# A change to a kernel

A Trainium2 kernel in raw Bass. Each change is traced through the code before it is run; then its result is given, and at the end why.

## The inputs

The reference program's inputs, by name, type and shape:

~~~text
dense_ctx: float32 [512, 16]
ids: int32 [512, 50]
tbl_0: float32 [1250, 300]
tbl_1: float32 [12500, 300]
tbl_2: float32 [1250, 300]
tbl_3: float32 [1250, 300]
tbl_4: float32 [1000, 300]
tbl_5: float32 [1000, 300]
tbl_6: float32 [1250, 300]
tbl_7: float32 [12500, 300]
tbl_8: float32 [12500, 300]
tbl_9: float32 [1250, 300]
tbl_10: float32 [1000, 300]
tbl_11: float32 [1250, 300]
tbl_12: float32 [12500, 300]
tbl_13: float32 [1000, 300]
tbl_14: float32 [1250, 300]
tbl_15: float32 [1250, 300]
tbl_16: float32 [1250, 300]
tbl_17: float32 [1250, 300]
tbl_18: float32 [1250, 300]
tbl_19: float32 [12500, 300]
tbl_20: float32 [1000, 300]
tbl_21: float32 [1000, 300]
tbl_22: float32 [1250, 300]
tbl_23: float32 [1250, 300]
tbl_24: float32 [1000, 300]
tbl_25: float32 [1000, 300]
tbl_26: float32 [1250, 300]
tbl_27: float32 [12500, 300]
tbl_28: float32 [1250, 300]
tbl_29: float32 [1000, 300]
tbl_30: float32 [1000, 300]
tbl_31: float32 [1000, 300]
tbl_32: float32 [1000, 300]
tbl_33: float32 [1000, 300]
tbl_34: float32 [1250, 300]
tbl_35: float32 [1000, 300]
tbl_36: float32 [1000, 300]
tbl_37: float32 [1250, 300]
tbl_38: float32 [1000, 300]
tbl_39: float32 [1250, 300]
tbl_40: float32 [1000, 300]
tbl_41: float32 [1000, 300]
tbl_42: float32 [1000, 300]
tbl_43: float32 [1250, 300]
tbl_44: float32 [1250, 300]
tbl_45: float32 [1250, 300]
tbl_46: float32 [1000, 300]
tbl_47: float32 [1000, 300]
tbl_48: float32 [1000, 300]
tbl_49: float32 [1000, 300]
r_label_embedding: float32 [512, 200, 300]
W_top1: float32 [216, 512]
b_top1: float32 [512]
W_top2: float32 [512, 256]
b_top2: float32 [256]
W_top3: float32 [256, 1]
L0_rec_w1: float32 [300, 8]
L0_rec_b1: float32 [8]
L0_rec_w2: float32 [8, 1]
L0_rec_w3: float32 [300, 8]
L0_rec_b3: float32 [8]
L0_rec_w4: float32 [8, 1]
L0_rec_w5: float32 [600, 300]
L0_rec_b5: float32 [300]
L0_rec_w6: float32 [300, 300]
L0_rec_b6: float32 [300]
L0_rec_w7: float32 [44850, 300]
L0_rec_b7: float32 [300]
L0_rec_w8: float32 [600, 300]
L0_rec_b8: float32 [300]
L0_rec_v: float32 [300, 4]
~~~

## The kernel

This version passes the check below. Lines that stand in the diff are not repeated here, as marked.

~~~python
from contextlib import ExitStack
import numpy as np
# ... lines 3 to 8 stand in the diff
AX = mybir.AxisListType
P = 128
B, F, E, K = 512, 50, 300, 200
T = 8
C = 4
BT = B // P
EC, ECH = 3, E // 3
CTX, H1, H2 = 16, 512, 256
KZ = K // 2
PAD = float(np.float32(-2 ** 32 + 1))
PAIRS = E * (E - 1) // 2
DG, TP = 5, 125
TR = DG * E // TP
ROUNDS = -(-PAIRS // (DG * E))
LAST = PAIRS - (ROUNDS - 1) * DG * E
# ... lines 24 to 39 stand in the diff
    return i, (i + d) % E, q < PAIRS
def build(nc, a, out):
    with ExitStack() as ctx:
        def sb(name, shape, dt=F32):
            return ctx.enter_context(nc.sbuf_tensor(name, shape, dt))
        def pb(name, shape):
# ... lines 46 to 78 stand in the diff
        ones = sb("ones", [1, P])
        z = sb("z", [P, K])
        o8 = sb("o8", [P, E])
        ids = sb("ids", [P, BT, F], I32)
        sa = sb("sa", [P, 2, F])
        es = sb("es", [P, 2, F])
        pr = sb("pr", [P, 2, 2, F])
        absum = sb("absum", [P, F])
        padded = sb("padded", [P, F], I32)
        padrow = sb("padrow", [P, F])
# ... lines 89 to 115 stand in the diff
        s_wsc = sem("score_weights_ready")
        s_g = sem("g_ready")
        s_gp = sem("g_product_ready")
        s_jf = sem("junk_free")
        s_ajf = sem("act_junk_free")
        s_df = sem("diag_free")
        s_sc = sem("scores_ready")
        s_e1 = sem("score_exp_ready")
        s_ab = sem("abs_ready")
        s_ms = sem("mask_steps")
        s_mx = sem("max_ready")
        s_p = sem("softmax_exp_ready")
# ... lines 128 to 141 stand in the diff
        s_o8 = sem("o8_summed")
        s_o8t = sem("o8_taken")
        s_lu = sem("labels_used")
        s_z = sem("z_ready")
        s_zt = sem("z_taken")
        s_ml = sem("tower_products")
        s_mle = sem("tower_evacuated")
        s_out = sem("out_written")
# ... lines 150 to 178 stand in the diff
            sp.dma_start(ctxT, a["ctxT"]).then_inc(s_top, 16)
            sp.dma_start(wt2, a["wt2"].rearrange("(c p) n -> p c n", p=P)).then_inc(s_top, 16)
# ... lines 181 to 196 stand in the diff
        @block.gpsimd
        def _(pool):
            pool.memset(ident[:, :], 0.0).then_inc(s_ident, 1)
            pool.memset(ones[:, :], 1.0).then_inc(s_ident, 1)
            pool.wait_ge(s_ident, 2)
            pool.affine_select(out=ident[:, :], in_=ident[:, :], compare_op=ALU.not_equal, fill=1.0, base=0,
# ... lines 203 to 216 stand in the diff
            dve.wait_ge(s_v, 32)
            dve.tensor_tensor(vi, vi, vj, ALU.mult).then_inc(s_gp, 1)
            dve.wait_ge(s_gp, 1)
            dve.tensor_reduce(g[:, :], vi, AX.X, ALU.add).then_inc(s_g, 1)
            dve.wait_ge(s_wsp, 1)
# ... lines 222 to 239 stand in the diff
                dve.wait_ge(s_e1, 2 * (t + 1))
                for s in range(2):
                    dve.copy_predicated(es[:, s, :], padded[:, :], padrow[:, :]).then_inc(s_ms, 1)
                dve.wait_ge(s_ms, 4 * t + 3)
                dve.tensor_reduce(nmax[:, :], es[:, :, :], AX.X, ALU.max).then_inc(s_ms, 1)
                dve.wait_ge(s_ms, 4 * t + 4)
# ... lines 246 to 309 stand in the diff
                    act.activation(es[:, s, :], sa[:, s, :], ACT.Exp, bias=wsc[:, s, E:E + 1]).then_inc(s_e1, 1)
                act.wait_ge(s_mx, t + 1)
# ... lines 312 to 382 stand in the diff
                    ins = act.activation(h1T[:, m, :], xp[:, 1, m * P:(m + 1) * P], ACT.Relu, bias=bt1[:, m:m + 1])
                ins.then_inc(s_mle, 1)
                act.wait_ge(s_ml, 4 * t + 3)
                for m in range(2):
                    ins = act.activation(h2T[:, m, :], xp[:, 2, m * P:(m + 1) * P], ACT.Relu, bias=bt2[:, m:m + 1])
# ... lines 388 to 393 stand in the diff
                chain(t + 1)
                tower(t)
            tower(BT - 1)
        @block.tensor
        def _(pe):
            pe.wait_ge(s_pre, 32)
            for n in range(2):
                ins = pe.matmul(acc[:, n, 0:E + 1], w12[:, n, :], wsw[:, n, :], start=True, stop=True)
            ins.then_inc(s_wsp, 1)
            pe.wait_ge(s_ident, 3)
            pe.wait_ge(s_wa, 16 * 7)
# ... lines 405 to 500 stand in the diff
                pe.wait_ge(s_ml, 4 * t + 1)
                pe.nop().then_inc(s_zt, 1)
                pe.wait_ge(s_mle, 4 * t + 1)
                pe.wait_ge(s_top, 16 * 7)
                for m in range(4):
                    ms = slice(m * P, (m + 1) * P)
                    for c in range(2):
                        pe.matmul(xp[:, 1, ms], wt1[:, c, ms], zT[:, c, :], start=c == 0, stop=False)
                    ins = pe.matmul(xp[:, 1, ms], wt1c[:, ms], ctxT[:, bass.ds(t * P, P)], start=False, stop=True)
                ins.then_inc(s_ml, 1)
                pe.wait_ge(s_mle, 4 * t + 2)
                for m in range(2):
                    for c in range(4):
                        ins = pe.matmul(xp[:, 2, m * P:(m + 1) * P], wt2[:, c, m * P:(m + 1) * P], h1T[:, c, :],
                                        start=c == 0, stop=c == 3)
                ins.then_inc(s_ml, 1)
                pe.wait_ge(s_mle, 4 * t + 3)
                for c in range(2):
                    ins = pe.matmul(xp[0:1, 0, 0:P], wt3[:, c:c + 1], h2T[:, c, :], start=c == 0, stop=c == 1)
                ins.then_inc(s_ml, 1)
                pe.wait_ge(s_mle, 4 * t + 4)
            chain(0)
            with pe.Fori(0, BT - 1) as t:
                chain(t + 1)
                tower(t)
            tower(BT - 1)
def layout(inputs):
    f = {k: np.ascontiguousarray(v) for k, v in inputs.items()}
    i, j, there = pair_order()
    lo, hi = np.minimum(i, j), np.maximum(i, j)
    row = np.where(there, lo * (2 * E - 1 - lo) // 2 + hi - lo - 1, PAIRS)
    grid = np.full((ROUNDS, TR, P), PAIRS)
# ... lines 533 to 539 stand in the diff
        at[:, :, 0:TP] = np.where(there, n, E).reshape(ROUNDS, TR, TP)
        d[name] = np.ascontiguousarray(v[at.reshape(ROUNDS * TR, P).T])
    d["ids"] = f["ids"]
    d["w13"] = np.stack([np.concatenate([f[f"L0_rec_w{n}"].T, f[f"L0_rec_b{n}"][:, None]], 1) for n in (1, 3)], 1)
    d["w24"] = np.stack([np.repeat(f[f"L0_rec_w{n}"], P, 1) for n in (2, 4)], 1)
    for n in (5, 6, 8):
# ... lines 546 to 552 stand in the diff
    d["bt2"] = np.ascontiguousarray(f["b_top2"].reshape(2, P).T)
    d["ctxT"] = np.ascontiguousarray(f["dense_ctx"].T)
    return {k: np.ascontiguousarray(x) for k, x in d.items()}
def kernel(**inputs):
    import concourse.bacc as bacc
    from concourse.bass_utils import run_bass_kernel_spmd
    nc = bacc.Bacc("TRN2", target_bir_lowering=False, num_devices=1)
    arrays = layout({k: np.asarray(v) for k, v in inputs.items()})
    aps = {k: nc.dram_tensor(f"in_{k}", v.shape, mybir.dt.from_np(v.dtype), kind="ExternalInput").ap()
           for k, v in arrays.items()}
    out = nc.dram_tensor("out_y", (B, 1), F32, kind="ExternalOutput").ap()
    build(nc, aps, out)
    r = run_bass_kernel_spmd(nc, [{f"in_{k}": v for k, v in arrays.items()}], core_ids=[0])
    return r.results[0]["out_y"]
~~~

## The check

Each version is built for the chip and then run in the instruction-level simulator with its race detector on. The run must end, and the outputs must be finite and agree with the reference within bounds. A version can fail by a data race, a semaphore race, a deadlock, NaN or inf, wrong values, a read of memory that it has not written, or a refusal by the build. The simulator fills memory that was never written with NaN and refuses most reads of bytes that still belong to an earlier tile.

## Change 1, to the kernel above

~~~diff
--- before.py
+++ after.py
@@ -3,6 +3,7 @@
 import concourse.bass as bass
 from concourse import mybir
 F32 = mybir.dt.float32
+F32R = mybir.dt.float32r
 I32 = mybir.dt.int32
 ALU = mybir.AluOpType
 ACT = mybir.ActivationFunctionType
@@ -24,16 +25,18 @@
 TLAST = -(-LAST // TP)
 PLAST = LAST - (TLAST - 1) * TP
 HW = E + E // 2
+TH = TR // 2
 GF = 10
 FG = F // GF
-DR = 10
-JR, AJR = 4, 2
+GR = 8
+DR = 5
+JR = 2
 XB = 3
-CR = 4
+CR = 3
 LK = 10
-LR = 10
+LR = 8
 LC = K // LK
-assert TR % XB == 0 and TR % CR == 0 and LC == 2 * LR and LR * LK * E == 2 * F * E
+assert TR % XB == 0 and TR % CR == 0 and (2 * LC) % LR == 0 and LK == GF and GF == 2 * DR and DR * 2 % JR == 0
 def pair_order():
     q = np.arange(ROUNDS * DG * E)
     i, d = q % E, q // E + 1
@@ -46,33 +49,47 @@
             return ctx.enter_context(nc.psum_tensor(name, shape, F32))
         def sem(name):
             return ctx.enter_context(nc.semaphore(name))
-        stream = sb("stream", [P, 2, F * E])
-        x = stream
-        lab = stream[:, :, :].rearrange("p s (r n) -> p (s r) n", r=LR // 2)
-        w7 = sb("w7", [P, 2, TR * E])
-        junk = w7[:, 1, 0:JR * E].rearrange("p (r e) -> p r e", r=JR)
-        ajunk = w7[:, 1, 4 * E:(4 + AJR) * E].rearrange("p (r e) -> p r e", r=AJR)
-        q_sb = w7[:, 1, 6 * E:8 * E].rearrange("p (a e) -> p a e", a=2)
-        qT = w7[0:ECH, 1, 8 * E:8 * E + 2 * EC * P].rearrange("p (c b) -> p c b", c=2 * EC)
+        stream = sb("stream", [P, GR, GF * E])
+        vi, vj = (stream[:, FG, n * ROUNDS * TR * C:(n + 1) * ROUNDS * TR * C]
+                  .rearrange("p (n c) -> p n c", c=C) for n in range(2))
+        raw = sb("raw", [P, 2, TH * E])
+        w7h = sb("w7h", [P, 2, TH * E], F32R)
+        w7l = sb("w7l", [P, 2, TH * E], F32R)
+        q_sb = raw[:, 1, 0:2 * E].rearrange("p (a e) -> p a e", a=2)
+        f6s = q_sb[:, 0, :]
+        qT = raw[0:ECH, 1, 2 * E:2 * E + 2 * EC * P].rearrange("p (c b) -> p c b", c=2 * EC)
+        hT, f6T = qT[:, 0:EC, :], qT[:, EC:2 * EC, :]
+        w12 = raw[0:T, 1, 0:2 * P].rearrange("p (a n) -> p a n", a=2)
+        wsw = raw[0:T, 1, 2 * P:2 * P + 2 * (E + 1)].rearrange("p (a n) -> p a n", a=2)
         cross = sb("cross", [P, BT, DG * E])
         flat = cross[:, :, :].rearrange("p t n -> p (t n)")
-        diag = flat[:, 0:DR * 2 * P].rearrange("p (r a n) -> p r a n", r=DR, a=2)
-        o = DR * 2 * P
-        wsc = flat[:, o:o + 2 * (E + 1)].rearrange("p (a n) -> p a n", a=2)
-        vi, vj = (stream[:, 1, n * ROUNDS * TR * C:(n + 1) * ROUNDS * TR * C]
-                  .rearrange("p (n c) -> p n c", c=C) for n in range(2))
-        wt1 = flat[0:KZ, 0:2 * H1].rearrange("p (c n) -> p c n", c=2)
-        wt1c = flat[0:CTX, 2 * H1:3 * H1]
-        ctxT = flat[0:CTX, 3 * H1:3 * H1 + B]
-        wt2 = flat[:, 4 * H1:4 * H1 + 4 * H2].rearrange("p (c n) -> p c n", c=4)
-        wt3 = flat[:, 4 * H1 + 4 * H2:4 * H1 + 4 * H2 + 2]
-        bt1 = flat[:, 4 * H1 + 4 * H2 + 2:4 * H1 + 4 * H2 + 6]
-        bt2 = flat[:, 4 * H1 + 4 * H2 + 6:4 * H1 + 4 * H2 + 8]
-        crossT = sb("crossT", [P, CR, B])
-        w5 = crossT[0:ECH, :, :].rearrange("p r b -> p (r b)")[:, 0:2 * EC * E].rearrange("p (c e) -> p c e", c=2 * EC)
-        w6 = sb("w6", [ECH, EC, E])
+        taken = [0]
+        def part(n):
+            taken[0] += n
+            assert taken[0] <= BT * DG * E
+            return slice(taken[0] - n, taken[0])
+        diag = flat[:, part(DR * 2 * P)].rearrange("p (r a n) -> p r a n", r=DR, a=2)
+        wsc = flat[:, part(2 * (E + 1))].rearrange("p (a n) -> p a n", a=2)
+        junk = flat[:, part(JR * E)].rearrange("p (r e) -> p r e", r=JR)
+        w5 = flat[0:ECH, part(2 * EC * E)].rearrange("p (c e) -> p c e", c=2 * EC)
+        w6 = flat[0:ECH, part(EC * E)].rearrange("p (c e) -> p c e", c=EC)
+        taken[0] = 0
+        wt1 = flat[0:KZ, part(2 * H1)].rearrange("p (c n) -> p c n", c=2)
+        wt1c = flat[0:CTX, part(H1)]
+        ctxT = flat[0:CTX, part(B)]
+        wt2 = flat[:, part(4 * H2)].rearrange("p (c n) -> p c n", c=4)
+        wt3, bt1, bt2 = flat[:, part(2)], flat[:, part(4)], flat[:, part(2)]
+        f7s = flat[:, part(E)]
+        f7T = flat[0:ECH, part(EC * P)].rearrange("p (c b) -> p c b", c=EC)
+        zT = flat[0:KZ, part(2 * P)].rearrange("p (c b) -> p c b", c=2)
+        h1T = flat[:, part(4 * P)].rearrange("p (c b) -> p c b", c=4)
+        h2T = flat[:, part(2 * P)].rearrange("p (c b) -> p c b", c=2)
+        y_sb = flat[0:1, part(B)]
+        crossTh = sb("crossTh", [P, CR, B], F32R)
+        crossTl = sb("crossTl", [P, CR, B], F32R)
         w8 = sb("w8", [ECH, 2 * EC, E])
         hh = sb("hh", [P, BT, HW])
+        o6 = sb("o6", [P, BT, E])
         g = sb("g", [P, ROUNDS * TR])
         ident = sb("ident", [P, P])
         brow = sb("brow", [1, 4, E])
@@ -89,27 +106,19 @@
         nmax = sb("nmax", [P, 2])
         psum_ = sb("psum_", [P, 2])
         rden = sb("rden", [P, 2, 2])
-        wf = w7[:, 0, :]
-        hcur, f7s, f6s = wf[:, 0:E], wf[:, E:2 * E], wf[:, 2 * E:3 * E]
-        hT, f7T, f6T = (wf[0:ECH, 3 * E + n * EC * P:3 * E + (n + 1) * EC * P]
-                        .rearrange("p (c b) -> p c b", c=EC) for n in range(3))
-        wg = w7[:, 1, :]
-        zT = wg[0:KZ, 0:2 * P].rearrange("p (c b) -> p c b", c=2)
-        h1T = wg[:, 2 * P:6 * P].rearrange("p (c b) -> p c b", c=4)
-        h2T = wg[:, 6 * P:8 * P].rearrange("p (c b) -> p c b", c=2)
-        y_sb = wg[0:1, 8 * P:8 * P + B]
-        w12 = w7[0:T, 1, 6 * E:6 * E + 2 * P].rearrange("p (a n) -> p a n", a=2)
-        wsw = w7[0:T, 1, 6 * E + 2 * P:6 * E + 2 * P + 2 * (E + 1)].rearrange("p (a n) -> p a n", a=2)
         acc = pb("acc", [P, BT, 512])
         xp = pb("xp", [P, XB, 512])
         po8 = pb("po8", [P, 512])
+        ajunk = po8[:, 0:E]
         s_ids = sem("ids_loaded")
         s_pre = sem("pool_weights_loaded")
         s_v = sem("v_loaded")
         s_wa = sem("w5_w6_w8_loaded")
         s_top = sem("top_weights_loaded")
-        s_gat = [[sem(f"gathered_{s}_{n}") for n in range(FG)] for s in range(2)]
-        s_w7 = [sem(f"w7_loaded_{s}") for s in range(2)]
+        s_gat = [sem(f"gathered_{n}") for n in range(GR)]
+        s_raw = [sem(f"w7_loaded_{s}") for s in range(2)]
+        s_wh = sem("w7_high_ready")
+        s_wl = sem("w7_low_ready")
         s_lab = [sem(f"labels_loaded_{s}") for s in range(LR)]
         s_ident = sem("ident_ready")
         s_wsp = sem("score_weights_summed")
@@ -128,14 +137,13 @@
         s_rd = sem("rden_ready")
         s_d = [sem("diag1_ready"), sem("diag2_ready")]
         s_pool = sem("pools_summed")
-        s_qe = sem("q_evacuated")
-        s_qt = sem("q_transposed")
-        s_qte = sem("qT_evacuated")
-        s_h = sem("h_summed")
+        s_te = sem("tail_evacuated")
+        s_tp = sem("tail_products")
         s_he = sem("h_evacuated")
         s_cr = sem("cross_ready")
         s_xt = sem("cross_transposed")
-        s_ce = sem("crossT_ready")
+        s_ch_ = sem("crossT_high_ready")
+        s_cl = sem("crossT_low_ready")
         s_cf = sem("crossT_free")
         s_ch = sem("chain_products")
         s_che = sem("chain_evacuated")
@@ -150,29 +158,34 @@
         block = ctx.enter_context(nc.Block())
         def scored(t):
             return 2 * F * t
+        def group(t, n):
+            n = FG * t + n
+            return n % GR, 16 * GF * (n // GR + 1)
+        STEPS = 7
+        CHUNKS = BT * LC
         @block.sync
         def _(sp):
             sp.dma_start(ids[:, :, :], a["ids"].rearrange("(t p) f -> p t f", p=P)).then_inc(s_ids, 16)
-            sp.dma_start(w12[:, :, :], a["w24"]).then_inc(s_pre, 16)
-            sp.dma_start(wsw[:, :, :], a["w13"]).then_inc(s_pre, 16)
+            sp.dma_start(w12, a["w24"]).then_inc(s_pre, 16)
+            sp.dma_start(wsw, a["w13"]).then_inc(s_pre, 16)
             sp.dma_start(vi, a["vi"]).then_inc(s_v, 16)
             sp.dma_start(vj, a["vj"]).then_inc(s_v, 16)
             sp.dma_start(w5, a["w5"].rearrange("(c p) e -> p c e", p=ECH)).then_inc(s_wa, 16)
-            sp.dma_start(w6[:, :, :], a["w6"].rearrange("(c p) e -> p c e", p=ECH)).then_inc(s_wa, 16)
+            sp.dma_start(w6, a["w6"].rearrange("(c p) e -> p c e", p=ECH)).then_inc(s_wa, 16)
             sp.dma_start(w8[:, :, :], a["w8"].rearrange("(c p) e -> p c e", p=ECH)).then_inc(s_wa, 16)
             for n, name in enumerate(("b5", "b6", "b7", "b8")):
                 sp.dma_start(brow[0:1, n, :], a[name].rearrange("(o e) -> o e", o=1)).then_inc(s_wa, 16)
-            sp.dma_start(w7[:, 0, :], a["w7"][0]).then_inc(s_w7[0], 16)
-            sp.wait_ge(s_he, BT)
-            sp.dma_start(w7[:, 1, :], a["w7"][1]).then_inc(s_w7[1], 16)
-            lab_d = a["lab"].rearrange("(t p) (h s n) -> t h s p n", p=P, h=2, s=LR)
+            sp.dma_start(raw[:, 0, :], a["w7"][0, 0]).then_inc(s_raw[0], 16)
+            sp.wait_ge(s_pool, BT)
             for s in range(LR):
-                sp.dma_start(lab[:, s, :], lab_d[0, 0, s]).then_inc(s_lab[s], 16)
-            with sp.Fori(1, ROUNDS // 2) as r:
+                sp.dma_start(stream[:, s, :], a["lab"][s]).then_inc(s_lab[s], 16)
+            sp.wait_ge(s_te, STEPS * BT)
+            sp.dma_start(raw[:, 1, :], a["w7"][0, 1]).then_inc(s_raw[1], 16)
+            with sp.Fori(1, ROUNDS) as r:
                 for s in range(2):
-                    sp.wait_ge(s_cf, TR * (2 * r + s - 1) + CR)
-                    sp.dma_start(w7[:, s, :], a["w7"][bass.ds(2 * r + s, 1), :, :].rearrange("r p n -> (r p) n"))\
-                      .then_inc(s_w7[s], 16)
+                    sp.wait_ge(s_wl, 2 * r + s - 1)
+                    sp.dma_start(raw[:, s, :], a["w7"][bass.ds(r, 1), s, :, :].rearrange("r p n -> (r p) n"))\
+                      .then_inc(s_raw[s], 16)
             sp.wait_ge(s_xt, TR * (ROUNDS - 1) + TLAST)
             sp.dma_start(wt1, a["wt1"][0:K, :].rearrange("(c p) n -> p c n", p=KZ)).then_inc(s_top, 16)
             sp.dma_start(wt1c, a["wt1"][K:K + CTX, :]).then_inc(s_top, 16)
@@ -181,16 +194,11 @@
             sp.dma_start(wt3, a["wt3"]).then_inc(s_top, 16)
             sp.dma_start(bt1, a["bt1"]).then_inc(s_top, 16)
             sp.dma_start(bt2, a["bt2"]).then_inc(s_top, 16)
-            def load_labels(t, half):
+            with sp.Fori(1, CHUNKS // LR) as r:
                 for s in range(LR):
-                    sp.wait_ge(s_lu, LR * (2 * t + half - 1) + s + 1)
-                    src = lab_d[t, half, s] if isinstance(t, int) else \
-                        lab_d[bass.ds(t, 1), half, s].rearrange("t p n -> (t p) n")
-                    sp.dma_start(lab[:, s, :], src).then_inc(s_lab[s], 16)
-            with sp.Fori(0, BT - 1) as t:
-                load_labels(t, 1)
-                load_labels(t + 1, 0)
-            load_labels(BT - 1, 1)
+                    sp.wait_ge(s_lu, LR * (r - 1) + s + 1)
+                    sp.dma_start(stream[:, s, :], a["lab"][bass.ds(LR * r + s, 1), :, :].rearrange("c p n -> (c p) n"))\
+                      .then_inc(s_lab[s], 16)
             sp.wait_ge(s_mle, 4 * BT)
             sp.dma_start(out.rearrange("b o -> o b"), y_sb).then_inc(s_out, 16)
             sp.wait_ge(s_out, 16)
@@ -203,14 +211,22 @@
                                pattern=[[-1, P]], channel_multiplier=1).then_inc(s_ident, 1)
             pool.wait_ge(s_ids, 16)
             for t in range(BT):
-                if t == 1:
-                    pool.wait_ge(s_g, 1)
                 for f in range(F):
-                    if t >= 2 and f % GF == 0:
-                        pool.wait_ge(s_df, F * (t - 2) + f + GF + DR)
-                    pool.indirect_dma_start(x[:, t % 2, f * E:(f + 1) * E], None, a[f"tbl_{f}"],
-                                            bass.IndirectOffsetOnAxis(ids[:, t, f:f + 1], 0))\
-                        .then_inc(s_gat[t % 2][f // GF], 16)
+                    slot, _ = group(t, f // GF)
+                    if f % GF == 0:
+                        n = FG * t + f // GF
+                        if n == FG:
+                            pool.wait_ge(s_g, 1)
+                        if n >= GR:
+                            pool.wait_ge(s_df, GF * (n - GR + 1) + DR)
+                    at = f % GF * E
+                    pool.indirect_dma_start(stream[:, slot, at:at + E], None, a[f"tbl_{f}"],
+                                            bass.IndirectOffsetOnAxis(ids[:, t, f:f + 1], 0)).then_inc(s_gat[slot], 16)
+            with pool.Fori(0, ROUNDS) as r:
+                for s in range(2):
+                    pool.wait_ge(s_wh, 2 * r + s + 1)
+                    pool.tensor_tensor(w7l[:, s, :], raw[:, s, :], w7h[:, s, :].bitcast(F32), ALU.subtract)\
+                        .then_inc(s_wl, 1)
         @block.vector
         def _(dve):
             dve.memset(padrow[:, :], PAD).then_inc(s_jf, JR)
@@ -222,18 +238,15 @@
             for n in range(2):
                 dve.tensor_copy(wsc[:, n, :], acc[:, n, 0:E + 1]).then_inc(s_wsc, 1)
             dve.wait_ge(s_wsc, 2)
-            def score(t, n, j):
+            def score(t, grp, i, j):
+                slot, _ = group(t, grp)
+                f = DR * i + j
                 for s in range(2):
-                    m = 2 * j + s
-                    dve.wait_ge(s_jf, scored(t) + 2 * (n - j) + m + 1)
-                    dve.scalar_tensor_tensor(junk[:, m % JR, :], x[:, t % 2, bass.ds(n * E, E)], 1.0,
+                    dve.wait_ge(s_jf, scored(t) + 2 * (GF * grp + f) + s + 1)
+                    dve.scalar_tensor_tensor(junk[:, s, :], stream[:, slot, bass.ds(f * E, E)], 1.0,
                                              wsc[:, s, 0:E], ALU.mult, ALU.mult,
-                                             accum_out=sa[:, s, bass.ds(n, 1)]).then_inc(s_jf, 1)
-            def gathered(t):
-                for grp in range(FG):
-                    dve.wait_ge(s_gat[t % 2][grp], 16 * GF * (t // 2 + 1))
+                                             accum_out=sa[:, s, bass.ds(GF * grp + f, 1)]).then_inc(s_jf, 1)
             def softmax(t):
-                dve.wait_ge(s_jf, scored(t + 1) + JR)
                 dve.wait_ge(s_ab, t + 1)
                 dve.tensor_scalar(padded[:, :], absum[:, :], 0.0, None, ALU.is_equal).then_inc(s_ms, 1)
                 dve.wait_ge(s_ms, 4 * t + 1)
@@ -246,64 +259,78 @@
                 dve.tensor_scalar(nmax[:, :], nmax[:, :], -1.0, None, ALU.mult).then_inc(s_mx, 1)
                 dve.wait_ge(s_p, 2 * (t + 1))
                 dve.reciprocal(rden[:, t % 2, :], psum_[:, :]).then_inc(s_rd, 1)
-            gathered(0)
-            with dve.Fori(0, FG) as grp:
-                for j in range(GF):
-                    score(0, GF * grp + j, j)
-            softmax(0)
-            dve.wait_ge(s_ident, 3)
-            for t in range(BT):
-                if t + 1 < BT:
-                    gathered(t + 1)
-                    dve.wait_ge(s_e1, 2 * (t + 1))
-                with dve.Fori(0, FG) as grp:
-                    for j in range(GF):
-                        n = GF * grp + j
-                        dve.wait_ge(s_df, F * t + n + 1)
-                        dve.tensor_scalar(diag[:, j, 0, :], ident[:, :], pr[:, t % 2, 0, bass.ds(n, 1)], None,
-                                          ALU.mult).then_inc(s_d[0], 1)
-                        if t + 1 < BT:
-                            score(t + 1, n, j)
+            for t in range(-1, BT):
+                for grp in range(FG):
+                    if t + 1 < BT:
+                        slot, count = group(t + 1, grp)
+                        dve.wait_ge(s_gat[slot], count)
+                    if t < 0:
+                        with dve.Fori(0, 2) as i:
+                            for j in range(DR):
+                                score(0, grp, i, j)
+                        continue
+                    if t == 0:
+                        dve.wait_ge(s_ident, 3)
+                    with dve.Fori(0, 2) as i:
+                        for j in range(DR):
+                            f = GF * grp + DR * i + j
+                            dve.wait_ge(s_df, F * t + f + 1)
+                            dve.tensor_scalar(diag[:, j, 0, :], ident[:, :], pr[:, t % 2, 0, bass.ds(f, 1)], None,
+                                              ALU.mult).then_inc(s_d[0], 1)
+                            if t + 1 < BT:
+                                score(t + 1, grp, i, j)
                 if t + 1 < BT:
                     softmax(t + 1)
+            def product(r, d):
+                dve.tensor_tensor(cross[:, :, d * E:(d + 1) * E], hh[:, :, 0:E],
+                                  hh[:, :, bass.ds(DG * r + d + 1, E)], ALU.mult).then_inc(s_cr, 1)
+            def low(r, k, rows):
+                n = TR * r + k
+                dve.wait_ge(s_ch_, n + 1)
+                dve.scalar_tensor_tensor(crossTl[0:rows, k % CR, :], xp[0:rows, k % XB, :], g[0:rows, bass.ds(n, 1)],
+                                         crossTh[0:rows, k % CR, :].bitcast(F32), ALU.mult, ALU.subtract)\
+                   .then_inc(s_cl, 1)
+            def round_(r, tiles, rows_last, more):
+                for k in range(tiles):
+                    low(r, k, TP if k + 1 < tiles else rows_last)
+                    for d in range(DG):
+                        if more and k == min((E * (d + 1) - 1) // TP, TR - 1):
+                            dve.wait_ge(s_xt, TR * r + k + 1)
+                            product(r + 1, d)
+            dve.wait_ge(s_tp, (STEPS - 1) * BT)
             dve.wait_ge(s_he, BT)
-            def products(r, after):
-                for d in range(DG):
-                    if after:
-                        last = min((E * (d + 1) - 1) // TP, TR - 1)
-                        dve.wait_ge(s_xt, TR * (r - 1) + last + 1)
-                    dve.tensor_tensor(cross[:, :, d * E:(d + 1) * E], hh[:, :, 0:E],
-                                      hh[:, :, bass.ds(DG * r + d + 1, E)], ALU.mult).then_inc(s_cr, 1)
-            products(0, False)
-            with dve.Fori(1, ROUNDS) as r:
-                products(r, True)
-            with dve.Fori(0, BT) as t:
-                dve.wait_ge(s_o8, t + 1)
-                dve.wait_ge(s_zt, t + 1)
-                dve.tensor_copy(o8[:, :], po8[:, 0:E]).then_inc(s_o8t, 1)
-                dve.wait_ge(s_o8t, t + 1)
-                for c in range(LC):
-                    dve.wait_ge(s_lab[c % LR], 16 * (2 * t + c // LR + 1))
+            for d in range(DG):
+                product(0, d)
+            with dve.Fori(0, ROUNDS - 1) as r:
+                round_(r, TR, TP, True)
+            round_(ROUNDS - 1, TLAST, PLAST, False)
+            with dve.Fori(0, BT // 2) as h:
+                for c in range(2 * LC):
+                    if c % LC == 0:
+                        t = 2 * h + c // LC
+                        dve.wait_ge(s_o8, t + 1)
+                        dve.wait_ge(s_zt, t + 1)
+                        dve.tensor_tensor(o8[:, :], po8[:, 0:E], o6[:, bass.ds(t, 1), :].rearrange("p t e -> p (t e)"),
+                                          ALU.add).then_inc(s_o8t, 1)
+                        dve.wait_ge(s_o8t, t + 1)
+                    dve.wait_ge(s_lab[c % LR], 16 * (2 * LC // LR * h + c // LR + 1))
                     for k in range(LK):
-                        sl = lab[:, c % LR, k * E:(k + 1) * E]
-                        col = c * LK + k
+                        sl = stream[:, c % LR, k * E:(k + 1) * E]
+                        col = c % LC * LK + k
                         ins = dve.tensor_tensor_reduce(sl, sl, o8[:, :], 1.0, 0.0, ALU.mult, ALU.add,
                                                        z[:, col:col + 1])
                     ins.then_inc(s_lu, 1)
-                dve.wait_ge(s_lu, LC * (t + 1))
-                dve.nop().then_inc(s_z, 1)
         @block.scalar
         def _(act):
             act.wait_ge(s_wsc, 2)
-            def absum_of(t, n, j):
-                act.wait_ge(s_ajf, F * t + n + 1)
-                act.activation(ajunk[:, j % AJR, :], x[:, t % 2, bass.ds(n * E, E)], ACT.Abs,
-                               accum_out=absum[:, bass.ds(n, 1)]).then_inc(s_ajf, 1)
-            def gathered(t):
-                for grp in range(FG):
-                    act.wait_ge(s_gat[t % 2][grp], 16 * GF * (t // 2 + 1))
+            def absum_of(t, grp, i, j):
+                slot, _ = group(t, grp)
+                f = DR * i + j
+                act.wait_ge(s_ajf, F * t + GF * grp + f + 1)
+                act.activation(ajunk, stream[:, slot, bass.ds(f * E, E)], ACT.Abs,
+                               accum_out=absum[:, bass.ds(GF * grp + f, 1)]).then_inc(s_ajf, 1)
             def softmax(t):
-                act.wait_ge(s_ajf, F * (t + 1) + AJR)
+                act.wait_ge(s_ajf, F * (t + 1) + 1)
                 act.nop().then_inc(s_ab, 1)
                 act.wait_ge(s_jf, scored(t + 1) + JR)
                 for s in range(2):
@@ -312,71 +339,99 @@
                 for s in range(2):
                     act.activation(pr[:, t % 2, s, :], es[:, s, :], ACT.Exp, bias=nmax[:, s:s + 1],
                                    accum_out=psum_[:, s:s + 1]).then_inc(s_p, 1)
-            def tail(t):
-                act.wait_ge(s_pool, t + 1)
-                act.wait_ge(s_rd, t + 1)
-                for s in range(2):
-                    act.activation(q_sb[:, s, :], acc[:, 2 * (t % 2) + s, 0:E], ACT.Copy,
-                                   scale=rden[:, t % 2, s:s + 1]).then_inc(s_qe, 1)
-                act.wait_ge(s_qt, t + 1)
-                for s in range(2):
-                    act.activation(qT[:, EC * s:EC * (s + 1), :],
-                                   xp[0:ECH, s, 0:EC * P].rearrange("p (c b) -> p c b", c=EC), ACT.Copy)\
-                       .then_inc(s_qte, 1)
-                act.wait_ge(s_h, t + 1)
-                act.activation(hh[:, t, 0:E], xp[:, 2, 0:E], ACT.Copy)
-                act.activation(hh[:, t, E:HW], xp[:, 2, 0:HW - E], ACT.Copy).then_inc(s_he, 1)
-            gathered(0)
-            with act.Fori(0, FG) as grp:
-                for j in range(GF):
-                    absum_of(0, GF * grp + j, j)
-            softmax(0)
-            act.wait_ge(s_ident, 3)
-            for t in range(BT):
                 act.wait_ge(s_p, 2 * (t + 1))
-                if t + 1 < BT:
-                    gathered(t + 1)
-                    act.wait_ge(s_ms, 4 * (t + 1))
-                with act.Fori(0, FG) as grp:
-                    for j in range(GF):
-                        n = GF * grp + j
-                        act.wait_ge(s_df, F * t + n + 1)
-                        act.activation(diag[:, j, 1, :], ident[:, :], ACT.Copy,
-                                       scale=pr[:, t % 2, 1, bass.ds(n, 1)]).then_inc(s_d[1], 1)
-                        if t + 1 < BT:
-                            absum_of(t + 1, n, j)
+            def chunks(ap):
+                return ap.rearrange("p (c b) -> p c b", b=P)
+            def tail(t, n):
+                if n:
+                    act.wait_ge(s_tp, (STEPS - 1) * t + n)
+                if n == 0:
+                    act.wait_ge(s_pool, t + 1)
+                    act.wait_ge(s_rd, t + 1)
+                    for s in range(2):
+                        ins = act.activation(q_sb[:, s, :], acc[:, 2 * (t % 2) + s, 0:E], ACT.Copy,
+                                             scale=rden[:, t % 2, s:s + 1])
+                elif n == 1:
+                    for s in range(2):
+                        ins = act.activation(qT[:, EC * s:EC * (s + 1), :], chunks(xp[0:ECH, s, 0:EC * P]), ACT.Copy)
+                elif n == 2:
+                    act.activation(hh[:, t, 0:E], xp[:, 2, 0:E], ACT.Copy)
+                    ins = act.activation(hh[:, t, E:HW], xp[:, 2, 0:HW - E], ACT.Copy)
+                elif n == 3:
+                    ins = act.activation(hT, chunks(xp[0:ECH, 0, 0:EC * P]), ACT.Copy)
+                elif n == 4:
+                    ins = act.activation(f6s, xp[:, 1, 0:E], ACT.Copy)
+                elif n == 5:
+                    ins = act.activation(f6T, chunks(xp[0:ECH, 0, 0:EC * P]), ACT.Copy)
+                elif n == 6:
+                    ins = act.activation(o6[:, t, :], xp[:, 2, 0:E], ACT.Copy)
+                ins.then_inc(s_te, 1)
+            for t in range(-1, BT):
+                if t >= 1:
+                    tail(t - 1, 0)
+                for grp in range(FG):
+                    if t + 1 < BT:
+                        slot, count = group(t + 1, grp)
+                        act.wait_ge(s_gat[slot], count)
+                        if t >= 0:
+                            act.wait_ge(s_ms, 4 * (t + 1))
+                    with act.Fori(0, 2) as i:
+                        for j in range(DR):
+                            f = GF * grp + DR * i + j
+                            if t >= 0:
+                                act.wait_ge(s_df, F * t + f + 1)
+                                act.wait_ge(s_ident, 3)
+                                act.activation(diag[:, j, 1, :], ident[:, :], ACT.Copy,
+                                               scale=pr[:, t % 2, 1, bass.ds(f, 1)]).then_inc(s_d[1], 1)
+                            if t + 1 < BT:
+                                absum_of(t + 1, grp, i, j)
+                    if t >= 1:
+                        tail(t - 1, grp + 1)
+                if t >= 1:
+                    tail(t - 1, FG + 1)
                 if t + 1 < BT:
                     softmax(t + 1)
-                tail(t)
-            act.wait_ge(s_g, 1)
+            for n in range(STEPS):
+                tail(BT - 1, n)
+            def high(r, s):
+                act.wait_ge(s_raw[s], 16 * (r + 1))
+                if not isinstance(r, int):
+                    act.wait_ge(s_cf, TR * r + TH * (s - 1) + CR)
+                act.activation(w7h[:, s, :], raw[:, s, :], ACT.Copy).then_inc(s_wh, 1)
             def evacuate(r, k, rows):
                 n = TR * r + k
                 act.wait_ge(s_xt, n + 1)
                 act.wait_ge(s_cf, n + 1)
-                act.activation(crossT[0:rows, k % CR, :], xp[0:rows, k % XB, :], ACT.Copy,
-                               scale=g[0:rows, bass.ds(n, 1)]).then_inc(s_ce, 1)
-            with act.Fori(0, ROUNDS - 1) as r:
-                for k in range(TR):
-                    evacuate(r, k, TP)
+                act.activation(crossTh[0:rows, k % CR, :], xp[0:rows, k % XB, :], ACT.Copy,
+                               scale=g[0:rows, bass.ds(n, 1)]).then_inc(s_ch_, 1)
+            def round_(r, tiles, rows_last, more):
+                for k in range(tiles):
+                    evacuate(r, k, TP if k + 1 < tiles else rows_last)
+                    if k == 2 and not (isinstance(r, int) and r == 0):
+                        high(r, 1)
+                    if k == 8 and more:
+                        high(r + 1, 0)
+            act.wait_ge(s_g, 1)
+            high(0, 0)
+            high(0, 1)
+            round_(0, TR, TP, False)
+            act.wait_ge(s_raw[0], 32)
+            act.wait_ge(s_cf, TR - TH + CR)
+            act.activation(w7h[:, 0, :], raw[:, 0, :], ACT.Copy).then_inc(s_wh, 1)
+            with act.Fori(1, ROUNDS - 1) as r:
+                round_(r, TR, TP, True)
+            act.wait_ge(s_raw[1], 16 * ROUNDS)
+            act.wait_ge(s_cf, TR * (ROUNDS - 1) + CR)
+            act.activation(w7h[:, 1, :], raw[:, 1, :], ACT.Copy).then_inc(s_wh, 1)
             for k in range(TLAST):
                 evacuate(ROUNDS - 1, k, TP if k + 1 < TLAST else PLAST)
             def chain(t):
-                act.wait_ge(s_cf, TR * (ROUNDS - 1) + TLAST + CR)
-                act.activation(hcur, hh[:, bass.ds(t, 1), 0:E].rearrange("p t e -> p (t e)"), ACT.Copy)
                 act.activation(f7s, acc[:, bass.ds(t, 1), 0:E].rearrange("p t e -> p (t e)"), ACT.Copy).then_inc(s_che, 1)
-                act.wait_ge(s_ch, 3 * t + 1)
-                act.activation(hT, xp[0:ECH, 0, 0:EC * P].rearrange("p (c b) -> p c b", c=EC), ACT.Copy)
-                act.activation(f7T, xp[0:ECH, 1, 0:EC * P].rearrange("p (c b) -> p c b", c=EC), ACT.Copy)\
-                   .then_inc(s_che, 1)
-                act.wait_ge(s_ch, 3 * t + 2)
-                act.activation(f6s, xp[:, 2, 0:E], ACT.Copy).then_inc(s_che, 1)
-                act.wait_ge(s_ch, 3 * t + 3)
-                act.activation(f6T, xp[0:ECH, 0, 0:EC * P].rearrange("p (c b) -> p c b", c=EC), ACT.Copy)\
-                   .then_inc(s_che, 1)
+                act.wait_ge(s_ch, t + 1)
+                act.activation(f7T, chunks(xp[0:ECH, 0, 0:EC * P]), ACT.Copy).then_inc(s_che, 1)
             def tower(t):
                 act.wait_ge(s_ml, 4 * t + 1)
-                act.activation(zT, xp[0:KZ, 0, 0:2 * P].rearrange("p (c b) -> p c b", c=2), ACT.Copy)\
-                   .then_inc(s_mle, 1)
+                act.activation(zT, chunks(xp[0:KZ, 0, 0:2 * P]), ACT.Copy).then_inc(s_mle, 1)
                 act.wait_ge(s_top, 16 * 7)
                 act.wait_ge(s_ml, 4 * t + 2)
                 for m in range(4):
@@ -388,6 +443,7 @@
                 ins.then_inc(s_mle, 1)
                 act.wait_ge(s_ml, 4 * t + 4)
                 act.activation(y_sb[:, bass.ds(t * P, P)], xp[0:1, 0, 0:P], ACT.Copy).then_inc(s_mle, 1)
+            act.wait_ge(s_cf, TR * (ROUNDS - 1) + TLAST + CR)
             chain(0)
             with act.Fori(0, BT - 1) as t:
                 act.wait_ge(s_o8, t + 1)
@@ -405,96 +461,98 @@
             pe.wait_ge(s_wsc, 2)
             pe.nop().then_inc(s_df, DR)
             pe.nop().then_inc(s_cf, CR)
-            pe.nop().then_inc(s_ajf, AJR)
+            pe.nop().then_inc(s_ajf, 1)
             pe.nop().then_inc(s_zt, 1)
+            def weighted(t, grp, i, j, start, stop):
+                slot, _ = group(t, grp)
+                f = DR * i + j
+                for s in range(2):
+                    pe.wait_ge(s_d[s], F * t + GF * grp + f + 1)
+                    ins = pe.matmul(acc[:, 2 * (t % 2) + s, 0:E], diag[:, j, s, :], stream[:, slot, bass.ds(f * E, E)],
+                                    start=start, stop=stop, skip_group_check=True)
+                ins.then_inc(s_df, 1)
+            def tail(t, n):
+                pe.wait_ge(s_te, STEPS * t + n)
+                if n == 1:
+                    for s in range(2):
+                        for c in range(EC):
+                            ins = pe.transpose(xp[0:ECH, s, c * P:(c + 1) * P], q_sb[:, s, c * ECH:(c + 1) * ECH],
+                                               ident[:, :])
+                elif n in (3, 5):
+                    src = hh[:, t, :] if n == 3 else f6s
+                    for c in range(EC):
+                        ins = pe.transpose(xp[0:ECH, 0, c * P:(c + 1) * P], src[:, c * ECH:(c + 1) * ECH], ident[:, :])
+                else:
+                    bank, row, left, right = {2: (2, 0, qT, w5), 4: (1, 1, hT, w6), 6: (2, 3, f6T, w8)}[n]
+                    count = 2 * EC if n == 2 else EC
+                    pe.matmul(xp[:, bank, 0:E], ones[:, :], brow[:, row, :], start=True, stop=False)
+                    for c in range(count):
+                        ins = pe.matmul(xp[:, bank, 0:E], left[:, c, :], right[:, c, :], start=False,
+                                        stop=c == count - 1)
+                ins.then_inc(s_tp, 1)
             for t in range(BT):
-                gat = s_gat[t % 2]
                 for grp in range(FG):
-                    pe.wait_ge(gat[grp], 16 * GF * (t // 2 + 1))
-                def weighted(f, j, start, stop):
-                    for s in range(2):
-                        pe.wait_ge(s_d[s], F * t + f + 1)
-                        ins = pe.matmul(acc[:, 2 * (t % 2) + s, 0:E], diag[:, j, s, :],
-                                        x[:, t % 2, bass.ds(f * E, E)], start=start, stop=stop,
-                                        skip_group_check=True)
-                    ins.then_inc(s_df, 1)
-                for j in range(GF):
-                    weighted(j, j, j == 0, False)
-                with pe.Fori(1, FG) as grp:
-                    for j in range(GF):
-                        weighted(GF * grp + j, j, False, j == GF - 1)
+                    slot, count = group(t, grp)
+                    pe.wait_ge(s_gat[slot], count)
+                    if grp in (0, FG - 1):
+                        for f in range(GF):
+                            weighted(t, grp, f // DR, f % DR, grp == 0 and f == 0, grp > 0 and f == GF - 1)
+                    else:
+                        with pe.Fori(0, 2) as i:
+                            for j in range(DR):
+                                weighted(t, grp, i, j, False, False)
+                    if t >= 1:
+                        tail(t - 1, grp + 1)
                 pe.wait_ge(s_df, F * (t + 1) + DR)
                 pe.nop().then_inc(s_pool, 1)
-                pe.wait_ge(s_qe, 2 * (t + 1))
-                for s in range(2):
-                    for c in range(EC):
-                        ins = pe.transpose(xp[0:ECH, s, c * P:(c + 1) * P], q_sb[:, s, c * ECH:(c + 1) * ECH], ident[:, :])
-                ins.then_inc(s_qt, 1)
-                pe.wait_ge(s_qte, 2 * (t + 1))
-                pe.matmul(xp[:, 2, 0:E], ones[:, :], brow[:, 0, :], start=True, stop=False)
-                for c in range(2 * EC):
-                    ins = pe.matmul(xp[:, 2, 0:E], qT[:, c, :], w5[:, c, :], start=False, stop=c == 2 * EC - 1)
-                ins.then_inc(s_h, 1)
-            pe.wait_ge(s_he, BT)
+                if t >= 1:
+                    tail(t - 1, STEPS - 1)
+            for n in range(1, STEPS):
+                tail(BT - 1, n)
+            pe.wait_ge(s_te, STEPS * BT)
             for t in range(BT):
                 pe.matmul(acc[:, t, 0:E], ones[:, :], brow[:, 2, :], start=True, stop=False, skip_group_check=True)
             def transpose(r, k, rows):
-                lo, hi = TP * k // E, (TP * k + rows - 1) // E
+                hi = (TP * k + rows - 1) // E
                 if k == 0 or hi > (TP * k - 1) // E:
                     pe.wait_ge(s_cr, DG * r + hi + 1)
                 for t in range(BT):
                     ins = pe.transpose(xp[0:rows, k % XB, t * P:(t + 1) * P], cross[:, t, TP * k:TP * k + rows], ident[:, :])
                 ins.then_inc(s_xt, 1)
-            def multiply(r, k, rows, slot, last=False):
-                pe.wait_ge(s_ce, TR * r + k + 1)
+            def multiply(r, k, rows, last=False):
+                if k % TH == 0:
+                    pe.wait_ge(s_wl, 2 * r + k // TH + 1)
+                pe.wait_ge(s_cl, TR * r + k + 1)
+                s, cols = k // TH, slice(k % TH * E, (k % TH + 1) * E)
                 for t in range(BT):
-                    ins = pe.matmul(acc[:, t, 0:E], crossT[0:rows, k % CR, t * P:(t + 1) * P],
-                                    w7[0:rows, slot, k * E:(k + 1) * E], start=False, stop=last, skip_group_check=True)
+                    bs = slice(t * P, (t + 1) * P)
+                    for left, right in ((crossTh, w7h), (crossTh, w7l), (crossTl, w7h)):
+                        ins = pe.matmul(acc[:, t, 0:E], left[0:rows, k % CR, bs], right[0:rows, s, cols],
+                                        start=False, stop=last and left is crossTl, skip_group_check=True)
                 ins.then_inc(s_cf, 1)
-            def round_(r, slot):
-                pe.wait_ge(s_w7[slot], 16 * ((r - slot) // 2 + 1) if isinstance(r, int) else 16 * (r2 + 1))
-                for k in range(TR):
-                    if k + 2 < TR:
-                        transpose(r, k + 2, TP)
-                    elif not isinstance(r, int) or r + 1 < ROUNDS:
-                        transpose(r + 1, k + 2 - TR, TP)
-                    multiply(r, k, TP, slot)
             transpose(0, 0, TP)
             transpose(0, 1, TP)
-            with pe.Fori(0, ROUNDS // 2 - 1) as r2:
-                round_(2 * r2, 0)
-                round_(2 * r2 + 1, 1)
-            round_(ROUNDS - 2, 0)
-            pe.wait_ge(s_w7[1], 16 * (ROUNDS // 2))
+            with pe.Fori(0, ROUNDS - 1) as r:
+                for k in range(TR):
+                    transpose(r + (k + 2) // TR, (k + 2) % TR, TP)
+                    multiply(r, k, TP)
             for k in range(TLAST):
                 if k + 2 < TLAST:
                     transpose(ROUNDS - 1, k + 2, TP if k + 3 < TLAST else PLAST)
-                multiply(ROUNDS - 1, k, TP if k + 1 < TLAST else PLAST, 1, last=k + 1 == TLAST)
+                multiply(ROUNDS - 1, k, TP if k + 1 < TLAST else PLAST, last=k + 1 == TLAST)
             def chain(t):
-                pe.wait_ge(s_che, 4 * t + 1)
-                for s, src in enumerate((hcur, f7s)):
-                    for c in range(EC):
-                        ins = pe.transpose(xp[0:ECH, s, c * P:(c + 1) * P], src[:, c * ECH:(c + 1) * ECH], ident[:, :])
+                pe.wait_ge(s_che, 2 * t + 1)
+                for c in range(EC):
+                    ins = pe.transpose(xp[0:ECH, 0, c * P:(c + 1) * P], f7s[:, c * ECH:(c + 1) * ECH], ident[:, :])
                 ins.then_inc(s_ch, 1)
-                pe.wait_ge(s_che, 4 * t + 2)
-                pe.matmul(xp[:, 2, 0:E], ones[:, :], brow[:, 1, :], start=True, stop=False)
-                for c in range(EC):
-                    ins = pe.matmul(xp[:, 2, 0:E], hT[:, c, :], w6[:, c, :], start=False, stop=c == EC - 1)
-                ins.then_inc(s_ch, 1)
-                pe.wait_ge(s_che, 4 * t + 3)
-                for c in range(EC):
-                    ins = pe.transpose(xp[0:ECH, 0, c * P:(c + 1) * P], f6s[:, c * ECH:(c + 1) * ECH], ident[:, :])
-                ins.then_inc(s_ch, 1)
-                pe.wait_ge(s_che, 4 * t + 4)
+                pe.wait_ge(s_che, 2 * t + 2)
                 if not isinstance(t, int):
                     pe.wait_ge(s_o8t, t)
-                pe.matmul(po8[:, 0:E], ones[:, :], brow[:, 3, :], start=True, stop=False)
-                for c in range(2 * EC):
-                    left = f6T[:, c, :] if c < EC else f7T[:, c - EC, :]
-                    ins = pe.matmul(po8[:, 0:E], left, w8[:, c, :], start=False, stop=c == 2 * EC - 1)
+                for c in range(EC):
+                    ins = pe.matmul(po8[:, 0:E], f7T[:, c, :], w8[:, EC + c, :], start=c == 0, stop=c == EC - 1)
                 ins.then_inc(s_o8, 1)
             def tower(t):
-                pe.wait_ge(s_z, t + 1)
+                pe.wait_ge(s_lu, LC * (t + 1))
                 for c in range(2):
                     ins = pe.transpose(xp[0:KZ, 0, c * P:(c + 1) * P], z[:, c * KZ:(c + 1) * KZ], ident[:, :])
                 ins.then_inc(s_ml, 1)
@@ -533,7 +591,8 @@
     grid[:, :, 0:TP] = row.reshape(ROUNDS, TR, TP)
     w7 = np.concatenate([f["L0_rec_w7"], np.zeros((1, E), np.float32)])
     d = {f"tbl_{n}": f[f"tbl_{n}"] for n in range(F)}
-    d["w7"] = w7[grid.transpose(0, 2, 1)].reshape(ROUNDS, P, TR * E)
+    halves = grid.reshape(ROUNDS, 2, TH, P).transpose(0, 1, 3, 2)
+    d["w7"] = w7[halves].reshape(ROUNDS, 2, P, TH * E)
     v = np.concatenate([f["L0_rec_v"], np.zeros((1, C), np.float32)])
     for name, n in (("vi", i), ("vj", j)):
         at = np.full((ROUNDS, TR, P), E)
@@ -546,7 +605,7 @@
         d[f"w{n}"] = f[f"L0_rec_w{n}"]
     for n in (5, 6, 7, 8):
         d[f"b{n}"] = f[f"L0_rec_b{n}"]
-    d["lab"] = f["r_label_embedding"].reshape(B, K * E)
+    d["lab"] = f["r_label_embedding"].reshape(BT, P, LC, LK * E).transpose(0, 2, 1, 3).reshape(BT * LC, P, LK * E)
     d["wt1"], d["wt2"] = f["W_top1"], f["W_top2"]
     d["wt3"] = np.ascontiguousarray(f["W_top3"].reshape(2, P).T)
     d["bt1"] = np.ascontiguousarray(f["b_top1"].reshape(4, P).T)
~~~

### Trace

1. Hunks in order.
 - Constants: F32R, TH, GR=8, DR=5, JR=2, CR=3, LR=8.
 - Buffers: `stream` becomes 8 group slots. `w7` splits into `raw`, `w7h`, `w7l`. `flat` is re-cut by `part`. `crossT` splits into high and low, `o6` is new, and `ajunk` moves to `po8`.
 - Semaphores: `s_gat` per slot, `s_raw`, `s_wh`, `s_wl`, `s_te`, `s_tp`, `s_ch_`, `s_cl` are new; `s_w7`, `s_qe`, `s_qt`, `s_qte`, `s_h`, `s_ce` go. `s_he` stays.
 - Sync: loads of `raw` and labels are re-gated.
 - Pool: gathers go by group slot, and a loop makes `w7l`.
 - Vector: scores by group, `low`, `product`, labels over two t per trip.
 - Scalar: `tail` in seven steps, `high`, `evacuate`, a shorter `chain`.
 - Tensor: `weighted`, `tail`, three F32R products, a shorter `chain`.
 - Host: `w7` in halves, `lab` in chunks.

2. Space. TR = 5*300/125 = 12, TH = 6, ROUNDS = 30. In bytes per partition: stream 96000, raw/w7h/w7l 43200, cross 24000, crossTh/l 12288, w8 7200, hh 7200, o6 4800, g 1440, ident 512, brow 4800, ones 512, z 800, o8 1200, ids 800. These come to 204752. sa, es, pr, absum, padded, padrow and the small tiles add 2232, giving 206984. The Trainium skill's SBUF page puts about 208 KiB (212992) in reach, so it fits. PSUM uses 4 + 3 + 1 = 8 banks.

3. `flat` cuts. First life: 1280 + 602 + 600 + 1800 + 900 = 5182. Second life: 1024, 512, 512, 1024, 8, 300, 384, 256, 512, 256, 512, ending at 5300. Both stay under 6000.

4. Gather slots. Group n = 5t + grp sits in slot n % 8. Group 5 lands on `vi`/`vj` (2*30*12*4 = 2880 of 3000 columns); `if n == FG: pool.wait_ge(s_g, 1)` covers the reads. Group 8 waits `s_df` >= 10*1 + 5 = 15: 5 initial plus the 10 products of group 0. The products of group 0 follow its scores through softmax(0), so every reader is finished. Group 19 waits 10*12 + 5 = 125, the end of group 11. The count asked for group 8 is 160*2 = 320, and its second set of ten starts only after that gate. No race here.

5. Is `sa` overwritten while the exponent reads it, now that `dve.wait_ge(s_e1, 2 * (t + 1))` before the scores is gone? The printed softmax still has `dve.wait_ge(s_e1, 2 * (t + 1))`, and the next scores follow it on the Vector queue. Its removed `s_jf` wait is covered as well, since Scalar raises `s_e1` after `act.wait_ge(s_jf, scored(t + 1) + JR)`. Closed.

6. `diag` ring: f = 5 needs `s_df` >= 6, so product 0 is done; f = 49 of t = 3 needs 200, so 195 products are done. Junk: 2f + s + 1 against an initial 2 gives the same ring of two. `ajunk` in `po8` is fp32, which Scalar may write to PSUM, and no TensorE write reaches `po8` before the chain.

7. Tail handshake. Scalar step n waits `s_tp` 6t + n; Tensor step n waits `s_te` 7t + n. For t = 0: Scalar step 0 gives 1, Tensor step 1 gives `s_tp` 1, and so on to Scalar step 6, `s_te` 7. For t = 3 the end is `s_tp` 24, `s_te` 28. Does the interleaving block? At t = 1 Scalar runs group 0's diagonals before `tail(0, 1)`, and Tensor runs group 0's products before its `tail(0, 1)`, so it proceeds. `acc` banks 0 and 1 are rewritten at t = 2, after Tensor's `tail(0, 6)` has waited for evacuations far past step 0. `rden` slot 0 is rewritten by softmax(2), which waits `s_p` 6, behind `tail(0, 0)` in Scalar's FIFO. Closed.

8. `raw[:, 1]` aliases. `w12`/`wsw` are read before `s_wsp`, then `s_wsc`; Scalar starts behind `s_wsc`, so `q_sb` comes later. The reload of that half waits `s_te` 28, which follows every Tensor read through `s_tp` 24. Label loads wait `s_pool` 4, when all gathered reads are over.

9. Vector after the pools. The lines are `dve.wait_ge(s_tp, (STEPS - 1) * BT)` (24, reachable by step 7) and then the unchanged `dve.wait_ge(s_he, BT)`, asking for 4. Who raises `s_he`? The removed Scalar `tail` ended with `act.activation(hh[:, t, E:HW], xp[:, 2, 0:HW - E], ACT.Copy).then_inc(s_he, 1)`. The new step 2 reads `ins = act.activation(hh[:, t, E:HW], xp[:, 2, 0:HW - E], ACT.Copy)`, and the one increment closing `tail` is `ins.then_inc(s_te, 1)`.

10. Could another line raise it? Sync's increments go to `s_ids, s_pre, s_v, s_wa, s_raw, s_lab, s_top, s_out`. Pool's go to `s_ident, s_gat, s_wl`. Vector's are `s_jf, s_gp, s_g, s_wsc, s_ms, s_mx, s_rd, s_d[0], s_cr, s_ch_`-gated `s_cl`, `s_o8t, s_lu`. Scalar's are `s_ajf, s_ab, s_e1, s_p, s_d[1], s_te, s_wh, s_ch_, s_che, s_mle`. Tensor's are `s_wsp, s_df, s_cf, s_ajf, s_zt, s_tp, s_pool, s_xt, s_ch, s_o8, s_ml`. The full bodies of these blocks are printed between the diff and the context. `s_he` is declared and waited on but has no increment; it stays at 0.

11. Consequence. Vector stops at that wait, so `product(0, d)` never raises `s_cr`. Tensor passes `pe.wait_ge(s_te, STEPS * BT)`, issues the bias products, and stops in `transpose(0, 0, TP)` at `s_cr` >= 1. Scalar runs `high(0, 0)` and `high(0, 1)` and stops in `evacuate` at `s_xt` >= 1. Pool makes two halves of `w7l` and stops at `s_wh` >= 3. Sync loads the two raw halves of round 1 and stops at `s_wl` >= 3. Nothing can move again.

12. Remaining places, briefly. The F32R operands are written as F32R by Scalar, Pool and Vector, and Pool touches only SBUF. K is 125 or 100 rows and N is 300, inside one bank. In `w7h`, Scalar's write of half 0 for round 1 waits `s_cf` >= 9, that is 6 products plus 3, so half 0 is free. Nothing there refuses the build on the printed lines.

13. Weighing: steps 4 to 8 found ordering closed up to the end of the pooling phase, and the build has no evident refusal. The missing `s_he` increment is met on every schedule, before any cross product exists. The forecast is a hang at `dve.wait_ge(s_he, BT)`.

Verdict before the run: it deadlocks (chance of passing: 2 in 100).

### Result

The version deadlocked.

~~~text
DeadlockException: Deadlock detected!
simulate(): machine quiescent with 27 timeline(s) still parked — deadlock:
  core 0 I-10639: parked on SemWait { wait: SyncWait { sync_type: semaphore, id: 146, ant_name: Some("cross_ready"), wait_mode: sem_ge_imm, wait_value: Some(1), wait_reg: None }, receive_overhead_ns: 29 }
  core 0 I-11231: parked on SemWait { wait: SyncWait { sync_type: semaphore, id: 116, ant_name: Some("w7_low_ready"), wait_mode: sem_ge_reg, wait_value: None, wait_reg: Some("SP_tmp_83") }, receive_overhead_ns: 0 }
  core 0 I-4961: parked on SemWait { wait: SyncWait { sync_type: semaphore, id: 145, ant_name: Some("h_evacuated"), wait_mode: sem_ge_imm, wait_value: Some(4), wait_reg: None }, receive_overhead_ns: 7 }
[cut]
~~~

## Trying a fix

Steps 9 and 10 found it: I-4961 is parked on "h_evacuated", value 4, the Vector wait `dve.wait_ge(s_he, BT)`. Parked "cross_ready" >= 1 and "w7_low_ready" match step 11. The preceding `s_tp` wait already orders every `hh` write, so the stale wait and its semaphore go.

~~~diff
--- before.py
+++ after.py
@@ -140,5 +140,4 @@
         s_te = sem("tail_evacuated")
         s_tp = sem("tail_products")
-        s_he = sem("h_evacuated")
         s_cr = sem("cross_ready")
         s_xt = sem("cross_transposed")
@@ -299,5 +298,4 @@
                             product(r + 1, d)
             dve.wait_ge(s_tp, (STEPS - 1) * BT)
-            dve.wait_ge(s_he, BT)
             for d in range(DG):
                 product(0, d)
~~~

`s_tp` reaches 24 only after Tensor's `tail(3, 6)`, whose `s_te` waits follow step 2 for all four t, so `hh` is complete and `w5`, `w6` and `diag` are read before `cross` is written. The cross rounds, F32R products, labels and tower now run for the first time. Their printed counts close: `s_cf` frees slots in threes and `s_lab` advances five laps per two t. F32R precision or an ordering slip there remains the risk. Chance of passing: 84 in 100.

The patched version passed the check.

The pass confirms that the missing `s_he` increment was the fault and that the rounds behind it run; the patched version was not run on a chip. The patch cures it: the dead wait goes, while the change's own `s_tp` wait of 24 orders the products. No order is added and no part of the change is given up. That wait is wider than `hh` and `w6` need; 22, after step 4 of the last t, would cover both.

## Why change 1 failed

The rule comes from the code: a wait for at least a count can end only if the lines that raise its semaphore add up to at least that count. In the passing kernel Scalar's `tail` closed each t with `.then_inc(s_he, 1)`, four in all. The seven-step `tail` has one increment, on `s_te`, so what the old wait protected has to rest on the `s_te` and `s_tp` handshake.

A chip would hang too (not run), since the Trainium skill's page on hangs lists unsatisfiable semaphore waits as a cause.

The trace in hindsight. The forecast was right. Steps 9 and 10 decided it, by setting the removed increment beside the new one and then listing the increments of all five engines. Recounted, 206984 bytes, 5182 and 5300 columns, gates 15 and 125, `s_tp` 24 and `s_te` 28 all stand.

Step 11's stops for Vector and Tensor match the message, and Sync's semaphore matches; Sync's value sits in a register. The result bears out step 12's view of the build, because the simulation ran. The patched version passing the check supports the orderings closed in steps 4 to 8, in the simulator only.

To carry over. When a change drops or moves an increment, as when shared counters replace a routine's per-step semaphores, list for every old semaphore still waited on the lines that raise it, and compare their total with the wait value.
